# A change to a kernel

A Trainium2 kernel in Tile for eight cores. Each change is traced through the code before it is run; then its result is given, and at the end why.

## The inputs

From the reference program:

~~~python
kernel_name = 'mk_recurrent_d1_jaxref_r2_4894c2'
_drawn_inputs = setup_float32
def setup_float32(seed: int=0):
    np.random.seed(seed)
    _w = jnp.asarray
    def _L0_attn_setup():
        import jax, jax.numpy as jnp
        import numpy as np
        LN_EPS = 1e-05
        key = jax.random.key(0)
        ks = jax.random.split(key, 5)
        B, S, E, H = (4, 512, 512, 16)
        sd = E ** (-0.5)
        return {'x': jax.random.normal(ks[0], (B, S, E), jnp.float32), 'Wq': jax.random.normal(ks[1], (E, E), jnp.float32) * sd, 'Wk': jax.random.normal(ks[2], (E, E), jnp.float32) * sd, 'Wv': jax.random.normal(ks[3], (E, E), jnp.float32) * sd, 'bias_table': jax.random.normal(ks[4], (2 * S - 1, H), jnp.float32) * 0.02, 'ln_gamma': jnp.ones((E,), jnp.float32), 'ln_beta': jnp.zeros((E,), jnp.float32)}
    _L0_attn_in = _L0_attn_setup()
    def _L0_ffn_setup():
        import jax, jax.numpy as jnp
        import numpy as np
        import math
        BETA = 0.9
        THRESHOLD = 1.0
        NUM_STEPS = 5
        ALPHA = 2.0
        @jax.custom_vjp
        def spike_fn(u):
            return (u > 0).astype(u.dtype)
        def _spike_fwd(u):
            return (spike_fn(u), u)
        def _spike_bwd(u, g):
            s = jnp.pi / 2.0 * ALPHA * u
            return (g * (ALPHA / 2.0) / (1.0 + s * s),)
        spike_fn.defvjp(_spike_fwd, _spike_bwd)
        key = jax.random.key(0)
        k1, k2, k3 = jax.random.split(key, 3)
        n_embd = 512
        x = jax.random.normal(k1, (4, 1024, n_embd), dtype=jnp.float32)
        W_fc = jax.random.normal(k2, (4 * n_embd, n_embd), dtype=jnp.float32) / math.sqrt(n_embd)
        W_proj = jax.random.normal(k3, (n_embd, 4 * n_embd), dtype=jnp.float32) / math.sqrt(4 * n_embd)
        return {'x': x, 'W_fc': W_fc, 'W_proj': W_proj}
    _L0_ffn_in = _L0_ffn_setup()
    _d = {'L0_attn_x': _L0_attn_in['x'], 'L0_attn_Wq': _L0_attn_in['Wq'], 'L0_attn_Wk': _L0_attn_in['Wk'], 'L0_attn_Wv': _L0_attn_in['Wv'], 'L0_attn_bias_table': _L0_attn_in['bias_table'], 'L0_attn_ln_gamma': _L0_attn_in['ln_gamma'], 'L0_attn_ln_beta': _L0_attn_in['ln_beta'], 'L0_ffn_W_fc': _L0_ffn_in['W_fc'], 'L0_ffn_W_proj': _L0_ffn_in['W_proj']}
    _x0 = _d['L0_attn_x']
    _d['L0_attn_x'] = jax.random.normal(jax.random.fold_in(jax.random.key(0), 1), (8, 1024, 512), dtype=_x0.dtype)
    del _x0
    return _d
def setup_float32(seed=0):
    import zlib
    import numpy as np
    out = dict(_drawn_inputs(seed))
    spreads = {'L0_attn_ln_gamma': (1.0, 0.2), 'L0_attn_ln_beta': (0.0, 0.1)}
    factors = {'L0_attn_Wq': 6.036, 'L0_attn_Wk': 5.863}
    for name, (base, spread) in spreads.items():
        noise = np.random.default_rng([zlib.crc32(name.encode()), seed]).standard_normal(out[name].shape)
        drawn = base * np.exp(spread * noise) if base else spread * noise
        out[name] = jnp.asarray(drawn.astype(out[name].dtype))
    for name, factor in factors.items():
        out[name] = (out[name] * factor).astype(out[name].dtype)
    return out
def setup_inputs():
    return {k: jnp.asarray(v).astype(jnp.bfloat16) for k, v in setup_float32(0).items()}
~~~

## The kernel

This version passes the check below.

~~~python
import contextlib
from collections import deque
import numpy as np
import concourse.bass as bass
import concourse.tile as tile
from concourse import mybir
from concourse.masks import make_identity
BF = mybir.dt.bfloat16
F32 = mybir.dt.float32
I32 = mybir.dt.int32
U16 = mybir.dt.uint16
AF = mybir.ActivationFunctionType
ALU = mybir.AluOpType
PSUM = bass.MemoryType.PSUM
DRAM = bass.MemoryType.DRAM
S, E, H, D, F = 1024, 512, 16, 32, 2048
NB, EK, FT = 8, 4, 16
SCALE = E ** -0.5
LN_EPS = 1e-5
SHIFT = 4.0
SUM_LO, SUM_HI = 1e-30, 1e30
XW = 1152
TABW = 1280
ENGINES = [getattr(mybir.EngineType, e) for e in ("PE", "DVE", "Activation", "Pool", "SP")]
MESH = ("core_a", "core_b", "hbm")
def input_shard_spec():
    return {
        "L0_attn_x": (MESH, None, None),
        "L0_attn_Wq": (("core_a", "core_b"), "hbm"),
        "L0_attn_Wk": (("core_a", "core_b"), "hbm"),
        "L0_attn_Wv": (("core_a", "core_b"), "hbm"),
        "L0_ffn_W_fc": (MESH, None),
        "L0_ffn_W_proj": (None, MESH),
    }
def _spike_count(y):
    mem = np.float32(0.0)
    count = 0
    for _ in range(5):
        reset = np.float32(1.0) if mem - np.float32(1.0) > 0 else np.float32(0.0)
        mem = np.float32(np.float32(np.float32(0.9) * mem) + y) - reset
        count += int(mem - np.float32(1.0) > 0)
    return count
def _bf16(v):
    bits = np.asarray([v], np.float32).view(np.uint32)
    return ((bits + 0x8000) & 0xFFFF0000).astype(np.uint32).view(np.float32)[0]
def _spike_thresholds():
    found = []
    for k in range(1, 6):
        lo, hi = np.float32(0.0), np.float32(2.0)
        while np.nextafter(lo, hi) < hi:
            mid = np.float32((lo + hi) / np.float32(2.0))
            if _spike_count(mid) >= k:
                hi = mid
            else:
                lo = mid
        found.append(float(lo))
    return found
def kernel(tc, ins, outs):
    nc = tc.nc
    out = outs[0]
    x_in = ins["L0_attn_x"]
    groups = [list(range(8))]
    thresholds = _spike_thresholds()
    rises = []
    levels = [(k / 5.0) / (1.0 + np.exp(-k / 5.0)) for k in range(1, 6)]
    for level in levels:
        rises.append(float(_bf16(level - sum(rises))))
    with contextlib.ExitStack() as stack:
        pool = lambda name, bufs, **kw: stack.enter_context(tc.tile_pool(name=name, bufs=bufs, **kw))
        const = pool("const", 1)
        small = pool("small", 8)
        work = pool("work", 2)
        ppool = pool("p", 26)
        xtoep = pool("xtoep", 2)
        gat = pool("gat", 2)
        dram = pool("dram", 1, space=DRAM)
        sc_pool = pool("sc", 3, space=PSUM)
        misc_pool = pool("misc", 2, space=PSUM)
        def misc(shape, dt=F32):
            return misc_pool.tile(shape, dt, name="misc", tag="misc")
        x_sb = const.tile([128, NB, E], BF, name="x_sb")
        wsh = ppool.tile([128, 3, 256], BF, name="wsh", tag="p")
        for i, nm in enumerate("kqv"):
            nc.scalar.dma_start(out=wsh[:, i, :], in_=ins["L0_attn_W" + nm][:, :])
        for t in range(0, NB, 2):
            nc.sync.dma_start(out=x_sb[:, t:t + 2, :], in_=x_in[0, t * 128:(t + 2) * 128, :].rearrange("(a p) c -> p a c", p=128))
        tab = work.tile([128, 8, H], BF, name="tab", tag="tab", bufs=1)
        rows = 2 * 512 - 1
        nc.sync.dma_start(out=tab[:, 0:7, :], in_=ins["L0_attn_bias_table"][0:896, :].rearrange("(a p) h -> p a h", p=128))
        nc.sync.dma_start(out=tab[0:127, 7, :], in_=ins["L0_attn_bias_table"][896:rows, :])
        fsh = ppool.tile([128, 2, 512], BF, name="fsh", tag="p")
        nc.sync.dma_start(out=fsh[:], in_=ins["L0_ffn_W_fc"][:, :].rearrange("(i p) c -> p i c", p=128))
        psh = ppool.tile([128, 4, 256], BF, name="psh", tag="p")
        nc.sync.dma_start(out=psh[:], in_=ins["L0_ffn_W_proj"][:, :].rearrange("(a p) c -> p a c", p=128))
        gamma = const.tile([128, E], BF, name="gamma")
        beta = const.tile([128, E], BF, name="beta")
        for t, nm in ((gamma, "gamma"), (beta, "beta")):
            nc.sync.dma_start(out=t[:], in_=ins["L0_attn_ln_" + nm][:].unsqueeze(0).broadcast_to([128, E]))
        head = tc.manual_schedule(engines={mybir.EngineType.PE, mybir.EngineType.DVE, mybir.EngineType.Activation})
        head.__enter__()
        ident = const.tile([128, 128], BF, name="ident")
        make_identity(nc, ident[:])
        nexpo = const.tile([128, 1], F32, name="nexpo")
        nc.gpsimd.memset(nexpo[:], -0.5)
        flip = const.tile([128, 128], BF, name="flip")
        negone = const.tile([128, 128], BF, name="negone")
        nc.vector.memset(negone[:], -1.0 / D)
        blk = const.tile([128, 128], BF, name="blk")
        nc.vector.memset(blk[:], 0.0)
        for j in range(4):
            nc.vector.memset(blk[32 * j:32 * j + 32, 32 * j:32 * j + 32], 1.0)
        onecol = const.tile([128, 1], BF, name="onecol")
        nc.vector.memset(onecol[:], 1.0)
        def gather(dst, src):
            with tc.collective(replica_groups=groups, shared_outs=[dst], sems=1) as cc:
                (recv,) = cc.sems
                inc = cc.remote_dma_broadcast_einops(dst, src, remote_sem=recv, repeat="R p f -> S p R f")
                cc.wait_inc(recv, inc, acquire=[dst])
        wq_all = gat.tile([128, 6144], BF, name="wq_all", tag="big")
        wmine = ppool.tile([128, 3, 2, 128], BF, name="wmine", tag="p")
        ps = misc([128, 3, 2, 128], BF)
        for i in range(3):
            for j in range(2):
                nc.tensor.transpose(ps[:, i, j, :], wsh[:, i, j * 128:(j + 1) * 128], ident[:])
            if i == 1:
                nc.scalar.copy(wmine[:, 0:2], ps[:, 0:2])
        nc.scalar.copy(wmine[:, 2], ps[:, 2])
        wkq = wq_all[:, 0:4096].rearrange("p (r f) -> p r f", r=8)
        wv = wq_all[:, 4096:6144].rearrange("p (r f) -> p r f", r=8)
        gather(wkq, wmine[:, 0:2].rearrange("p i j c -> p (i j c)"))
        gather(wv, wmine[:, 2].rearrange("p j c -> p (j c)"))
        kqview = wkq.rearrange("p (a b) (i j c) -> p a b i j c", b=2, i=2, j=2)
        vview = wv.rearrange("p (a b) (j c) -> p a b j c", b=2, j=2)
        def wqkv(nm, g, e):
            return kqview[:, g, e // 2, "kq".index(nm), e % 2, :]
        xnT = const.tile([128, EK, S], BF, name="xnT")
        o_bias = const.tile([128, NB, E], BF, name="o_bias")
        xnR = o_bias[:].rearrange("p (e a) c -> p e (a c)", e=EK)
        def moments(src):
            st = small.tile([128, 6], F32, name="st", tag="st")
            nc.vector.bn_stats(st[:], src)
            return st
        def aggregate(st):
            mv = small.tile([128, 2], F32, name="mv", tag="mv")
            nc.vector.bn_aggr(mv[:], st[:])
            return mv
        def inv_std(mv):
            rstd = small.tile([128, 1], F32, name="rstd", tag="rstd")
            nc.vector.tensor_scalar(rstd[:], mv[:, 1:2], LN_EPS, None, op0=ALU.add)
            nc.gpsimd.tensor_tensor(rstd[:], rstd[:], nexpo[:], op=ALU.pow)
            return rstd
        def norm_in(t, mv, rstd):
            xn = work.tile([128, E], BF, name="xn", tag="xn")
            nc.vector.tensor_scalar(xn[:], x_sb[:, t, :], mv[:, 0:1], rstd[:], op0=ALU.subtract, op1=ALU.mult)
            cols = slice(t * 128, t * 128 + 128)
            ps = sc_pool.tile([128, EK, 128], F32, name="xr", tag="sc")
            for e in range(EK):
                nc.tensor.matmul(ps[:, e, :], xn[:, e * 128:(e + 1) * 128], flip[:], start=e == 0, stop=e == EK - 1)
            nc.scalar.copy(xnR[:, :, cols], ps[:])
            ps = misc([128, EK, 128], BF)
            for e in range(EK):
                nc.tensor.transpose(ps[:, e, :], xn[:, e * 128:(e + 1) * 128], ident[:])
            nc.scalar.copy(xnT[:, :, cols], ps[:])
        st, mvs, rst = {}, {}, {}
        def feed(t):
            if t < NB:
                st[t] = moments(x_sb[:, t, :])
            if t == 0:
                nc.vector.tensor_copy(flip[:], ident[:, ::-1])
            if 0 <= t - 1 < NB:
                mvs[t - 1] = aggregate(st[t - 1])
            if t >= 2:
                norm_in(t - 2, mvs[t - 2], rst[t - 2])
            if 0 <= t - 1 < NB:
                rst[t - 1] = inv_std(mvs[t - 1])
        for t in range(NB):
            feed(t)
        kT = const.tile([128, 4, S], BF, name="kT")
        qT = const.tile([128, 4, S], BF, name="qT")
        kvar = const.tile([128, 4], F32, name="kvar")
        SH = {}
        def proj_k(g):
            ssb = small.tile([128, 2], BF, name="ssb", tag="ssb")
            ss = small.tile([128, 2], F32, name="ss", tag="ss")
            for c in range(2):
                yield 1.05
                ps = misc([128, 512])
                for e in range(EK):
                    nc.tensor.matmul(ps[:], wqkv("k", g, e), xnR[:, e, c * 512:(c + 1) * 512], start=e == 0, stop=e == EK - 1)
                kc = kT[:, g, c * 512:(c + 1) * 512]
                junk = work.tile([128, 512], BF, name="qsq", tag="qsq")
                if g == 0 and c == 1:
                    nc.scalar.activation(junk[:], ps[:], AF.Square, accum_out=ss[:, c:c + 1])
                    nc.vector.tensor_copy(kc, ps[:])
                else:
                    nc.vector.tensor_copy(kc, ps[:])
                    nc.vector.scalar_tensor_tensor(junk[:], kc, 1.0, kc, op0=ALU.mult, op1=ALU.mult, accum_out=ss[:, c:c + 1])
                nc.vector.tensor_copy(ssb[:, c:c + 1], ss[:, c:c + 1])
            yield 0.1
            ps = misc([128, 1])
            for c in range(2):
                nc.tensor.matmul(ps[:], blk[:], ssb[:, c:c + 1], start=c == 0, stop=c == 1)
            nc.vector.tensor_scalar(kvar[:, g:g + 1], ps[:], SHIFT * SHIFT / (D * S), None, op0=ALU.mult)
        def proj_q(g, hf):
            yield 0.0
            yield 1.05
            cols = slice(hf * 512, hf * 512 + 512)
            ps = misc([128, 512])
            for e in range(EK):
                nc.tensor.matmul(ps[:], wqkv("q", g, e), xnT[:, e, cols], start=e == 0, stop=e == EK - 1)
            qsq = work.tile([128, 512], BF, name="qsq", tag="qsq")
            nc.vector.tensor_copy(qT[:, g, cols], ps[:])
            nc.vector.tensor_tensor(qsq[:], qT[:, g, cols], qT[:, g, cols], op=ALU.mult)
            yield 0.27
            ps2 = misc([128, 512])
            nc.tensor.matmul(ps2[:], blk[:], qsq[:], start=True, stop=True)
            sh = work.tile([128, 512], U16, name="shift", tag="shift", bufs=5)
            SH[(g, hf)] = sh[:].bitcast(BF)
            msq = work.tile([128, 512], BF, name="msq", tag="msq", bufs=1)
            nc.vector.tensor_scalar(msq[:], ps2[:], kvar[:, g:g + 1], None, op0=ALU.mult)
            half = work.tile([128, 512], U16, name="half", tag="half", bufs=1)
            nc.vector.tensor_scalar(half[:], msq[:].bitcast(U16), 1, None, op0=ALU.logical_shift_right)
            nc.vector.tensor_scalar(sh[:], half[:], float(0x1FBD), None, op0=ALU.add)
        V1 = const.tile([128, NB, H, 34], BF, name="V1")
        nc.gpsimd.memset(V1[:, :, :, 32:33], 1.0)
        def proj_v(tb):
            yield 1.05
            ps = misc([128, 512])
            for e in range(EK):
                nc.tensor.matmul(ps[:].rearrange("p (a c) -> p a c", a=4), xnR[:, e, tb * 128:(tb + 1) * 128],
                                 vview[:, :, e // 2, e % 2, :], start=e == 0, stop=e == EK - 1)
            nc.vector.tensor_copy(V1[:, tb, :, 0:32], ps[:].rearrange("p (h d) -> p h d", d=32))
        VP = []
        def prefix_v():
            yield 0.0
            Vp = gat.tile([128, NB - 1, E], BF, name="Vp", tag="big")
            VP.append(Vp)
            acc = ppool.tile([128, E], F32, name="vacc", tag="p")
            for i in range(7):
                v = V1[:, i, :, 0:32]
                av = acc[:].rearrange("p (h d) -> p h d", d=32)
                if i == 0:
                    nc.gpsimd.tensor_copy(av, v)
                else:
                    nc.gpsimd.tensor_tensor(av, av, v, op=ALU.add)
                nc.gpsimd.tensor_copy(Vp[:, i, :], acc[:])
        tabd = dram.tile([H, TABW], BF, name="tabd")
        def table():
            yield 0.6
            ps = misc([128, 8, 128], BF)
            for a in range(8):
                n = 128 if a < 7 else 127
                nc.tensor.transpose(ps[0:H, a, 0:n], tab[0:n, a, :], ident[0:n, 0:n])
            tabT = work.tile([H, TABW], BF, name="tabT", tag="tabT", bufs=1)
            flat = ps[0:H].rearrange("p a c -> p (a c)")
            nc.vector.tensor_copy(tabT[:, 0:rows], flat[:, 0:rows])
            nc.vector.tensor_copy(tabT[:, rows:TABW], flat[:, rows - 1:rows].broadcast_to([H, TABW - rows]))
            nc.sync.dma_start(out=tabd[:], in_=tabT[:])
        wfcT = const.tile([128, 8, EK * 256], BF, name="wfcT")
        wpT = const.tile([128, 8, 2 * E], BF, name="wpT")
        def share_fc():
            yield 1.0
            mine = ppool.tile([128, EK, 2, 128], BF, name="fmine", tag="p")
            for i in range(2):
                ps = misc([128, EK, 128], BF)
                for e in range(EK):
                    nc.tensor.transpose(ps[:, e, :], fsh[:, i, e * 128:(e + 1) * 128], ident[:])
                nc.vector.tensor_copy(mine[:, :, i, :], ps[:])
            gather(wfcT[:], mine[:].rearrange("p e i c -> p (e i c)"))
        def share_proj():
            yield 1.0
            mine = ppool.tile([128, 2, 4, 128], BF, name="pmine", tag="p")
            for i in range(2):
                ps = misc([128, 4, 128], BF)
                for a in range(4):
                    nc.tensor.transpose(ps[:, a, :], psh[:, a, i * 128:(i + 1) * 128], ident[:])
                nc.vector.tensor_copy(mine[:, i, :, :], ps[:])
            gather(wpT[:], mine[:].rearrange("p i a c -> p (i a c)"))
        o_sb = const.tile([128, NB, E], BF, name="o_sb")
        started = set()
        CHUNKS = [(0, 4), (4, 2), (6, 1), (7, 1)]
        LAST = NB - 1
        def heads_of(t, pr, sb0, nsb, npr=1):
            return t[:, sb0:sb0 + nsb, pr * 64:(pr + npr) * 64]
        def bias_pair(pr):
            ps = None
            for jj in range(2):
                h = pr * 2 + jj
                xt = xtoep.tile([128, XW], BF, name="xt", tag="xt")
                src = bass.AP(tabd.tensor, tabd.offset + h * TABW, [[1, 128], [1, XW]])
                nc.sync.dma_start(out=xt[:], in_=src)
                yield 0.9
                if jj == 0:
                    ps = misc([128, NB, 2, 32])
                for dd in range(0, -8, -1):
                    nb = NB + dd
                    nc.tensor.matmul(ps[:, 0:nb, jj, :], xt[:, (dd + 7) * 128:(dd + 8) * 128], V1[:, -dd:NB, h, 0:32],
                                     start=dd == 0, stop=False)
                nc.tensor.matmul(ps[:, 1:NB, jj, :], xt[:, 1024:1152], VP[0][:, :, h * 32:h * 32 + 32], start=False, stop=True)
            nc.vector.tensor_copy(o_bias[:, :, pr * 64:pr * 64 + 64], ps[:].rearrange("p s j d -> p s (j d)"))
            started.add(pr)
            for c, (sb0, nsb) in enumerate(CHUNKS):
                if (pr, c) in started:
                    ov = heads_of(o_sb, pr, sb0, nsb)
                    nc.gpsimd.tensor_tensor(ov, ov, heads_of(o_bias, pr, sb0, nsb), op=ALU.add)
        P = {}
        def burst(c, g, b):
            sb0, nsb = CHUNKS[c]
            hf, w, n = sb0 // 4, nsb * 128, 4 // nsb
            off = sb0 * 128 - hf * 512
            pp = [ppool.tile([128, 2, 512], BF, name="p", tag="p") for _ in range(2)]
            sc = [sc_pool.tile([128, 2, 512], F32, name="sc", tag="sc") for _ in range(2)]
            for i in range(n):
                tb = b * n + i
                P[(c, g, tb)] = [(p, i * w) for p in pp]
                for j in range(4):
                    r = slice(32 * j, 32 * j + 32)
                    nc.tensor.matmul(sc[j // 2][:, j % 2, i * w:(i + 1) * w], kT[r, g, tb * 128:(tb + 1) * 128],
                                     qT[r, g, sb0 * 128:sb0 * 128 + w], start=i == 0, stop=False, tile_position=(32 * j, 0))
            for j in range(4):
                r = slice(32 * j, 32 * j + 32)
                nc.tensor.matmul(sc[j // 2][:, j % 2, :].rearrange("p (n w) -> p n w", n=n), negone[r, :],
                                 SH[(g, hf)][r, off:off + w].unsqueeze(1).broadcast_to([32, n, w]),
                                 start=False, stop=True, tile_position=(32 * j, 0))
            for i in range(2):
                nc.scalar.activation(pp[i][:], sc[i][:], AF.Exp, scale=SCALE)
        rsum = const.tile([128, H, NB], F32, name="rsum")
        def pv(c, g, part, parts, late=False):
            sb0, nsb = CHUNKS[c]
            nh = 4 // parts
            h0 = g * 4 + part * nh
            ps = None
            for jj in range(nh):
                if jj * nsb % 4 == 0:
                    yield 0.85
                if ps is None:
                    ps = misc([128, nh, nsb, 33])
                j = part * nh + jj
                for sb in range(nsb):
                    for tb in range(NB):
                        p, o = P[(c, g, tb)][j // 2]
                        nc.tensor.matmul(ps[:, jj, sb, :], p[:, j % 2, o + sb * 128:o + (sb + 1) * 128], V1[:, tb, g * 4 + j, 0:33],
                                         start=tb == 0, stop=tb == NB - 1)
            rs = rsum[:, h0:h0 + nh, sb0:sb0 + nsb]
            nc.vector.tensor_copy(rs, ps[:, :, :, 32])
            rcp = small.tile([128, nh, nsb], F32, name="rcp", tag="rcp")
            nc.vector.reciprocal(rcp[:], rs)
            rb = rcp[:].unsqueeze(3).broadcast_to([128, nh, nsb, 32])
            prs = list(range(h0 // 2, (h0 + nh) // 2))
            ov = heads_of(o_sb, prs[0], sb0, nsb, len(prs)).rearrange("p s (j d) -> p j s d", j=nh)
            if all(pr in started for pr in prs):
                bv = heads_of(o_bias, prs[0], sb0, nsb, len(prs)).rearrange("p s (j d) -> p j s d", j=nh)
                tmp = work.tile([128, nh, nsb, 32], F32, name="tmp", tag="tmp")
                nc.vector.tensor_tensor(tmp[:], ps[:, :, :, 0:32], rb, op=ALU.mult)
                (nc.vector if late else nc.gpsimd).tensor_tensor(ov, bv, tmp[:], op=ALU.add)
            else:
                assert not any(pr in started for pr in prs)
                nc.vector.tensor_tensor(ov, ps[:, :, :, 0:32], rb, op=ALU.mult)
            for pr in prs:
                started.add((pr, c))
            if sb0 == LAST:
                nc.vector.bn_stats(last_st[:, g, :], o_sb[:, LAST, g * 128:g * 128 + 128])
        last_st = const.tile([128, 4, 6], F32, name="last_st")
        hT = {}
        def fc(hf, ft):
            yield 1.05
            if ft % 2 == 0:
                hT[(hf, ft // 2)] = ppool.tile([128, 2, 512], BF, name="hT", tag="p")
            ps = misc([128, 512])
            for e in range(EK):
                nc.tensor.matmul(ps[:], wfcT[:, ft // 2, e * 256 + (ft % 2) * 128:e * 256 + (ft % 2) * 128 + 128],
                                 xnT[:, e, hf * 512:hf * 512 + 512], start=e == 0, stop=e == EK - 1)
            u = work.tile([128, 512], BF, name="u", tag="u")
            dst = hT[(hf, ft // 2)][:, ft % 2, :]
            if hf == 1 and ft % 2 == 0:
                nc.scalar.activation(u[:], ps[:], AF.Relu)
                nc.vector.tensor_tensor(dst, u[:], u[:], op=ALU.mult)
            else:
                nc.vector.tensor_scalar(u[:], ps[:], 0.0, None, op0=ALU.max)
                (nc.vector if hf else nc.gpsimd).tensor_tensor(dst, u[:], u[:], op=ALU.mult)
        G = {}
        def proj(hf, tt):
            ps = None
            for ft in range(FT):
                if ft % 4 == 0:
                    yield 1.05
                if ps is None:
                    ps = misc([128, 512])
                nc.tensor.matmul(ps[:], hT[(hf, ft // 2)][:, ft % 2, tt * 128:(tt + 1) * 128],
                                 wpT[:, ft // 2, (ft % 2) * E:(ft % 2 + 1) * E], start=ft == 0, stop=ft == FT - 1)
            y = ppool.tile([128, 512], F32, name="y", tag="p")
            nc.scalar.copy(y[:], ps[:])
            t = hf * 4 + tt
            if t == LAST - 1:
                passed = [ppool.tile([128, 2, 512], BF, name="passed", tag="p") for _ in range(3)]
                G[t] = [passed[k // 2][:, k % 2, :] for k in range(5)]
                for k in range(5):
                    nc.vector.tensor_scalar(G[t][k], y[:], thresholds[k], rises[k], op0=ALU.is_gt, op1=ALU.mult)
            else:
                gt = work.tile([128, E], BF, name="g", tag="g", bufs=4)
                spikes(y[:], gt[:], 512)
                G[t] = gt
                waiting.append(t)
                finish_waiting()
        def add_steps(m, n):
            ps = sc_pool.tile([128, n], F32, name="sc", tag="sc")
            for k in range(5):
                nc.tensor.matmul(ps[:], ident[:], m[k], start=k == 0, stop=k == 4)
            return ps
        def finished(sb):
            gt = G.pop(sb)
            mv = aggregate(moments(o_sb[:, sb, :]))
            rstd = inv_std(mv)
            z = work.tile([128, E], BF, name="z", tag="z")
            fin = gat.tile([128, E], BF, name="fin", tag="fin")
            nc.vector.tensor_scalar(z[:], o_sb[:, sb, :], mv[:, 0:1], rstd[:], op0=ALU.subtract, op1=ALU.mult)
            nc.vector.tensor_tensor(z[:], z[:], gamma[:], op=ALU.mult)
            nc.vector.tensor_tensor(z[:], z[:], beta[:], op=ALU.add)
            nc.vector.tensor_tensor(z[:], z[:], gt[:], op=ALU.mult)
            nc.vector.tensor_tensor(fin[:], z[:], x_sb[:, sb, :], op=ALU.add)
            return fin
        def landing():
            return (spare.pop() if spare else big_tile())[:, 0:8 * E].rearrange("p (r c) -> p r c", r=8)
        def store(sb, every):
            nc.sync.dma_start(out=out[:, sb * 128:(sb + 1) * 128, :].rearrange("r p e -> p r e"), in_=every)
        def finish(sb):
            fin = finished(sb)
            every = landing()
            gather(every, fin[:])
            store(sb, every)
        def spikes(y, gt, n):
            nc.vector.tensor_scalar(gt, y, thresholds[0], float(levels[0]), op0=ALU.is_gt, op1=ALU.mult)
            for k in range(1, 5):
                lv = work.tile([128, 512], BF, name="lv", tag="lv")
                nc.vector.tensor_scalar(lv[:, 0:n], y, thresholds[k], float(levels[k]), op0=ALU.is_gt, op1=ALU.mult)
                nc.vector.tensor_tensor(gt, gt, lv[:, 0:n], op=ALU.max)
        def last_norm(mv, rstd, z):
            nc.vector.tensor_scalar(z[:], o_sb[:, LAST, :], mv[:, 0:1], rstd[:], op0=ALU.subtract, op1=ALU.mult)
            nc.vector.tensor_tensor(z[:], z[:], gamma[:], op=ALU.mult)
            nc.vector.tensor_tensor(z[:], z[:], beta[:], op=ALU.add)
        def last_tiles(prev, c):
            hf, tt = divmod(LAST, 4)
            G[LAST - 1] = add_steps(G[LAST - 1], E)
            fin_a = finished(LAST - 1)
            free = wfcT[:].rearrange("p a b -> p (a b)")
            every_a = free[:, 0:8 * E].rearrange("p (r c) -> p r c", r=8)
            every_b = free[:, 8 * E:16 * E].rearrange("p (i r c) -> p i r c", i=2, r=8)
            big = big_tile()
            fin = gat.tile([128, E], BF, name="fin", tag="fin")
            z = work.tile([128, E], BF, name="z", tag="z")
            y = ppool.tile([128, 512], F32, name="y", tag="p")
            cols = [slice(i * 256, i * 256 + 256) for i in range(2)]
            g = {}
            def merge(i):
                t = work.tile([128, 512], BF, name="lv", tag="lv")
                nc.vector.tensor_tensor(t[:, 0:256], z[:, cols[i]], g[i], op=ALU.mult)
                nc.vector.tensor_tensor(fin[:, cols[i]], t[:, 0:256], x_sb[:, LAST, cols[i]], op=ALU.add)
            def proj_half(i):
                ps = misc([128, 256])
                for ft in range(FT):
                    a = (ft % 2) * E + i * 256
                    nc.tensor.matmul(ps[:], hT[(hf, ft // 2)][:, ft % 2, tt * 128:(tt + 1) * 128],
                                     wpT[:, ft // 2, a:a + 256], start=ft == 0, stop=ft == FT - 1)
                nc.scalar.copy(y[:, cols[i]], ps[:])
            def steps(i):
                m = ppool.tile([128, 5, 256], BF, name="steps", tag="steps", bufs=2)
                for k in range(5):
                    nc.vector.tensor_scalar(m[:, k, :], y[:, cols[i]], thresholds[k], rises[k], op0=ALU.is_gt, op1=ALU.mult)
                return [m[:, k, :] for k in range(5)]
            with tc.collective(replica_groups=groups, shared_outs=[every_a, every_b], sems=3) as cc:
                def send(k, dst, src):
                    return cc.remote_dma_broadcast_einops(dst, src, remote_sem=cc.sems[k], repeat="R p f -> S p R f")
                inc = send(2, every_a, fin_a[:])
                run(pv(*prev, 0, 1, late=True))
                low = check_sums(c)
                proj_half(0)
                proj_half(1)
                count = count_rows(low)
                cc.wait_inc(cc.sems[2], inc, acquire=[every_a])
                store(LAST - 1, every_a)
                mv = aggregate(last_st)
                rstd = inv_std(mv)
                m = steps(0)
                g[0] = add_steps(m, 256)[:]
                last_norm(mv, rstd, z)
                flag = make_flag(count)
                bad = load_flag(flag, c)
                with tc.If(bad > 0, preferred_fallthrough_block=True, label=f"sums{c}"):
                    true_max_attention(c, big)
                    mv = aggregate(moments(o_sb[:, LAST, :]))
                    last_norm(mv, inv_std(mv), z)
                m = steps(1)
                g[1] = add_steps(m, 256)[:]
                incs = []
                for i in range(2):
                    merge(i)
                    incs.append(send(i, every_b[:, i], fin[:, cols[i]]))
                for i in range(2):
                    cc.wait_inc(cc.sems[i], incs[i], acquire=[every_b[:, i]])
            for i in range(2):
                nc.sync.dma_start(out=out[:, LAST * 128:(LAST + 1) * 128, cols[i]].rearrange("r p e -> p r e"), in_=every_b[:, i])
        def check_sums(c):
            sb0, nsb = CHUNKS[c]
            ok = work.tile([128, H, nsb], F32, name="ok", tag="ok", bufs=1)
            rs = rsum[:, :, sb0:sb0 + nsb]
            nc.vector.tensor_scalar(ok[:], rs, SUM_LO, None, op0=ALU.is_ge)
            nc.vector.scalar_tensor_tensor(ok[:], rs, SUM_HI, ok[:], op0=ALU.is_le, op1=ALU.mult)
            low = small.tile([128, 1], BF, name="low", tag="low", bufs=1)
            nc.vector.tensor_reduce(low[:], ok[:], axis=mybir.AxisListType.XY, op=ALU.min)
            return low
        def read_check(low):
            return make_flag(count_rows(low))
        def count_rows(low):
            ps = misc([1, 1])
            nc.tensor.matmul(ps[:], low[:], onecol[:], start=True, stop=True)
            return ps
        def make_flag(ps):
            flag = small.tile([1, 1], I32, name="flag", tag="flag", bufs=2)
            nc.vector.tensor_scalar(flag[:], ps[:], 127.5, None, op0=ALU.is_lt)
            return flag
        def load_flag(flag, c):
            bad = nc.values_load(flag[0:1, 0:1], min_val=0, max_val=1)
            tc.mark_branch_hint_location(f"sums{c}", bad, engines=ENGINES)
            return bad
        spare = []
        def big_tile():
            return gat.tile([128, 6144], BF, name="big", tag="big")
        def fall_back(bad, c):
            big = big_tile()
            spare.append(big)
            with tc.If(bad > 0, preferred_fallthrough_block=True, label=f"sums{c}"):
                true_max_attention(c, big)
            checked.add(c)
            finish_waiting()
        def true_max_attention(c, slow):
            with tc.For_i(CHUNKS[c][0], sum(CHUNKS[c]), 1) as sb:
                with tc.For_i(0, 4, 1) as g:
                    qs, ks = slow[:, 0:128], slow[:, 128:1152]
                    p, pT = (slow[:, a:a + 1024].rearrange("p (a c) -> p a c", a=2) for a in (1152, 2176))
                    vs = slow[:, 3200:3200 + NB * 4 * 34].rearrange("p (t h d) -> p t h d", t=NB, h=4)
                    on = slow[:, 4288:4416]
                    sc = sc_pool.tile([128, 2, 512], F32, name="sc", tag="sc")
                    aux = sc_pool.tile([128, 1024], F32, name="aux", tag="sc")
                    ps_slow = aux[:, 0:256].bitcast(BF).rearrange("p (i c) -> p i c", i=4)
                    acc = aux[:, 512:545]
                    nc.vector.tensor_copy(qs, qT[:, bass.ds(g, 1), bass.ds(sb * 128, 128)].rearrange("p g c -> p (g c)"))
                    nc.vector.tensor_copy(ks, kT[:, bass.ds(g, 1), :].rearrange("p g c -> p (g c)"))
                    nc.vector.tensor_copy(vs[:, :, :, 0:33], V1[:, :, bass.ds(g * 4, 4), 0:33])
                    for j in range(4):
                        r = slice(32 * j, 32 * j + 32)
                        for i in range(2):
                            nc.tensor.matmul(sc[:, i, :], qs[r, :], ks[r, i * 512:(i + 1) * 512],
                                             start=True, stop=True, tile_position=(32 * j, 0))
                        mx = small.tile([128, 1], F32, name="mx", tag="mx", bufs=1)
                        nc.vector.tensor_reduce(mx[:], sc[:].rearrange("p a c -> p (a c)"), axis=mybir.AxisListType.X, op=ALU.max)
                        nc.vector.tensor_scalar(mx[:], mx[:], -SCALE, None, op0=ALU.mult)
                        nc.scalar.activation(p, sc[:], AF.Exp, scale=SCALE, bias=mx[:])
                        for i in range(2):
                            for k in range(4):
                                nc.tensor.transpose(ps_slow[:, k, :], p[:, i, k * 128:(k + 1) * 128], ident[:])
                            nc.vector.tensor_copy(pT[:, i, :], ps_slow.rearrange("p i c -> p (i c)"))
                        for tb in range(NB):
                            nc.tensor.matmul(acc, pT[:, tb // 4, (tb % 4) * 128:(tb % 4 + 1) * 128], vs[:, tb, j, 0:33],
                                             start=tb == 0, stop=tb == NB - 1)
                        rc = small.tile([128, 1], F32, name="rc", tag="rc", bufs=1)
                        nc.vector.reciprocal(rc[:], acc[:, 32:33])
                        nc.vector.tensor_scalar(on[:, 32 * j:32 * j + 32], acc[:, 0:32], rc[:], None, op0=ALU.mult)
                    sl = (slice(None), bass.ds(sb, 1), bass.ds(g * 128, 128))
                    nc.vector.tensor_tensor(o_sb[sl].rearrange("p s d -> p (s d)"), on, o_bias[sl].rearrange("p s d -> p (s d)"), op=ALU.add)
        def run(gen):
            for _ in gen:
                pass
        waiting = []
        checked = set()
        def chunk_of(sb):
            return next(c for c, (a, n) in enumerate(CHUNKS) if a <= sb < a + n)
        def finish_waiting():
            while waiting and chunk_of(waiting[0]) in checked:
                finish(waiting.pop(0))
        class Filler:
            def __init__(self):
                self.items = deque()
                self.cost = None
                self.gen = None
            def add(self, gen, front=False):
                (self.items.appendleft if front else self.items.append)(gen)
            def spend(self, credit):
                while True:
                    if self.gen is None:
                        if not self.items:
                            return 0.0
                        self.gen = self.items.popleft()
                        self.cost = next(self.gen, None)
                    if self.cost is not None and credit < self.cost * 0.6:
                        return credit
                    if self.cost is not None:
                        credit -= self.cost
                        self.cost = next(self.gen, None)
                    if self.cost is None:
                        self.gen = None
        def weave(*gens):
            live = list(gens)
            pending = [next(g, None) for g in live]
            while any(p is not None for p in pending):
                for i, g in enumerate(live):
                    if pending[i] is not None:
                        yield pending[i]
                        pending[i] = next(g, None)
        def seq(*gens):
            for g in gens:
                yield from g
        def step(gen, n=1):
            for _ in range(n):
                next(gen, None)
        head.__exit__(None, None, None)
        order = tc.manual_schedule(engines={mybir.EngineType.PE})
        order.__enter__()
        k0, q0 = proj_k(0), proj_q(0, 0)
        step(k0)
        step(q0, 2)
        step(k0)
        feed(NB)
        step(q0)
        feed(NB + 1)
        step(k0)
        run(k0)
        run(q0)
        run(proj_v(0))
        run(proj_v(1))
        fill = Filler()
        fill.add(share_fc())
        fill.add(share_proj())
        fill.add(weave(proj_k(1), proj_q(1, 0), seq(*[proj_v(tb) for tb in range(2, 5)])))
        fill.add(weave(proj_k(2), proj_q(2, 0), seq(*[proj_v(tb) for tb in range(5, 8)])))
        fill.add(prefix_v())
        fill.add(table())
        fill.add(weave(proj_k(3), proj_q(3, 0), seq(fc(0, 0), fc(0, 1), fc(0, 2))))
        for g in range(4):
            fill.add(weave(proj_q(g, 1), seq(fc(0, 3 + 3 * g), fc(0, 4 + 3 * g))))
            fill.add(bias_pair(2 * g))
            fill.add(fc(0, 5 + 3 * g))
            fill.add(bias_pair(2 * g + 1))
        fill.add(fc(0, 15))
        for tt in range(4):
            fill.add(proj(0, tt))
        for ft in range(FT):
            fill.add(fc(1, ft))
        for tt in range(3):
            fill.add(proj(1, tt))
        credit = 0.0
        prev = None
        pending = None
        for c, (sb0, nsb) in enumerate(CHUNKS):
            for g in range(4):
                attn = iter(())
                for b in range(2 * nsb):
                    burst(c, g, b)
                    if b == 0 and prev is not None:
                        parts = max(1, CHUNKS[prev[0]][1] // 2)
                        attn = seq(*[pv(*prev, i, parts, prev[0] == 3) for i in range(parts)])
                    credit += 2.05
                    for _ in range(2 if b == 0 else 1):
                        cost = next(attn, None)
                        credit -= cost or 0.0
                    slot = 2 * nsb * g + b
                    if pending is not None:
                        if slot == 1:
                            if nsb < 4:
                                run(attn)
                            low = check_sums(pending)
                        if slot == 3:
                            flag = read_check(low)
                        if slot == 5:
                            assert all(pr in started for pr in range(8))
                            fall_back(load_flag(flag, pending), pending)
                            pending = None
                    credit = fill.spend(credit)
                run(attn)
                prev = (c, g)
            pending = c
        fill.spend(1e9)
        order.__exit__(None, None, None)
        tail = tc.manual_schedule(engines={mybir.EngineType.PE, mybir.EngineType.DVE, mybir.EngineType.Pool, mybir.EngineType.Activation})
        tail.__enter__()
        last_tiles(prev, pending)
        tail.__exit__(None, None, None)
~~~

## The check

Each version is built for the chip and then run in the instruction-level simulator with its race detector on. The run must end, and the outputs must be finite and agree with the reference within bounds. A version can fail by a data race, a semaphore race, a deadlock, NaN or inf, wrong values, a read of memory that it has not written, or a refusal by the build. The simulator fills memory that was never written with NaN and refuses most reads of bytes that still belong to an earlier tile. Tile gives a tile its slot at its first write; tiles of one tag take their slots in the order in which the code first writes them, while other ready work may be reordered; a deadlock over slots is found when the kernel is built.

## Change 1, to the kernel above

~~~diff
--- before.py
+++ after.py
@@ -407,15 +407,19 @@
             for k in range(5):
                 nc.tensor.matmul(ps[:], ident[:], m[k], start=k == 0, stop=k == 4)
             return ps
-        def finished(sb):
-            gt = G.pop(sb)
+        Z = {}
+        def normed(sb):
             mv = aggregate(moments(o_sb[:, sb, :]))
             rstd = inv_std(mv)
-            z = work.tile([128, E], BF, name="z", tag="z")
-            fin = gat.tile([128, E], BF, name="fin", tag="fin")
+            z = ppool.tile([128, E], BF, name="z", tag="p") if sb == LAST - 1 else work.tile([128, E], BF, name="z", tag="z")
             nc.vector.tensor_scalar(z[:], o_sb[:, sb, :], mv[:, 0:1], rstd[:], op0=ALU.subtract, op1=ALU.mult)
             nc.vector.tensor_tensor(z[:], z[:], gamma[:], op=ALU.mult)
             nc.vector.tensor_tensor(z[:], z[:], beta[:], op=ALU.add)
+            return z
+        def finished(sb):
+            gt = G.pop(sb)
+            z = Z.pop(sb, None) or normed(sb)
+            fin = gat.tile([128, E], BF, name="fin", tag="fin")
             nc.vector.tensor_tensor(z[:], z[:], gt[:], op=ALU.mult)
             nc.vector.tensor_tensor(fin[:], z[:], x_sb[:, sb, :], op=ALU.add)
             return fin
@@ -484,17 +488,18 @@
                 g[0] = add_steps(m, 256)[:]
                 last_norm(mv, rstd, z)
                 flag = make_flag(count)
+                merge(0)
+                m = steps(1)
+                g[1] = add_steps(m, 256)[:]
                 bad = load_flag(flag, c)
                 with tc.If(bad > 0, preferred_fallthrough_block=True, label=f"sums{c}"):
                     true_max_attention(c, big)
                     mv = aggregate(moments(o_sb[:, LAST, :]))
                     last_norm(mv, inv_std(mv), z)
-                m = steps(1)
-                g[1] = add_steps(m, 256)[:]
-                incs = []
-                for i in range(2):
-                    merge(i)
-                    incs.append(send(i, every_b[:, i], fin[:, cols[i]]))
+                    merge(0)
+                incs = [send(0, every_b[:, 0], fin[:, cols[0]])]
+                merge(1)
+                incs.append(send(1, every_b[:, 1], fin[:, cols[1]]))
                 for i in range(2):
                     cc.wait_inc(cc.sems[i], incs[i], acquire=[every_b[:, i]])
             for i in range(2):
@@ -531,6 +536,8 @@
             with tc.If(bad > 0, preferred_fallthrough_block=True, label=f"sums{c}"):
                 true_max_attention(c, big)
             checked.add(c)
+            if c == chunk_of(LAST - 1):
+                Z[LAST - 1] = normed(LAST - 1)
             finish_waiting()
         def true_max_attention(c, slow):
             with tc.For_i(CHUNKS[c][0], sum(CHUNKS[c]), 1) as sb:
~~~

### Trace

1. The hunks in order.
 - Hunk 1: `finished` is split. `normed(sb)` does the LayerNorm of `o_sb[:, sb, :]`. For `sb == LAST - 1` its `z` comes from `ppool` tag "p", otherwise from `work` tag "z". `finished` takes `Z.pop(sb, None) or normed(sb)`.
 - Hunk 2, in `last_tiles`: `merge(0)`, `steps(1)` and `g[1] = add_steps(m, 256)[:]` move ahead of `load_flag` and the `If`. A second `merge(0)` ends the `If` body. After it come send 0, `merge(1)`, send 1. Tags touched: PSUM "sc", "steps", "lv", and tiles `fin` and `z`.
 - Hunk 3: `fall_back` stores `Z[LAST - 1] = normed(LAST - 1)` when `c == chunk_of(LAST - 1)`.

2. Hunk 3, when it runs. `LAST - 1` is 6 and CHUNKS[2] is (6, 1), so `chunk_of(6)` is 2. `pending` is 2 during chunk 3, whose slots are 2*1*g + b, from 0 to 7; slot 5 is g=2, b=1. Is `o_sb[:, 6, :]` complete by then? The last pv of chunk 2, (2,3), is started at slot 0 and drained by `run(attn)`, at the latest before `check_sums(2)` at slot 1. The bias adds are covered by `assert all(pr in started ...)`. The `If` of `fall_back` that may rewrite row 6 is traced before `normed`. Later pv work in chunk 3 writes row 7 only. The bytes are final, and Tile tracks the dependency.

3. Does the "p" tile for `z` overfill 26 slots? It is 1 KiB inside a slot sized by [128, 2, 512] bf16, so no byte is added. It lives from slot 5 of chunk 3 to `finished(6)`. Beside it a generous count is eight `hT` of half 1, four P tiles of the current group, four of the previous one, three `passed` and two `y`: 21, with `z` 22. The `hT` of half 0 precede half 1 in the filler queue and have been consumed once half-1 projections run. If the filler lags so that few half-1 `hT` exist, half-0 tiles stand in their place. No cycle appears here.

4. Hunk 1, the operands. `Z.pop(sb, None) or normed(sb)` takes the truth value of a tile object. The printed lines do not define it; if it were false, `normed(6)` would run again over the same final `o_sb` and give the same values. The multiply by `gt` reads the PSUM tile from `add_steps(G[6], E)` as its only PSUM input, with `z` in SBUF, which the Trainium skill's PSUM page allows on VectorE. For tiles 4 and 5, `normed` takes the `work` tile as before.

5. Hunk 2, the values when the branch is not taken. `last_norm(mv, rstd, z)` writes `z`; `merge(0)` reads `z[:, 0:256]`, `g[0]` and `x_sb`, and writes `fin[:, 0:256]`. `steps(1)` reads `y[:, 256:512]`, written by `proj_half(1)`. Send 0 follows the `If`, then `merge(1)` and send 1. Each value has a writer under its own name before its read.

6. The values when the branch is taken. `true_max_attention` rewrites `o_sb` row 7, `last_norm` rewrites `z`, and the inner `merge(0)` rewrites `fin[:, 0:256]`. `merge(1)` reads the new `z`. Nothing has been sent from `fin` before the `If`, so no remote copy holds the old half. The semaphores are also as before: send 0 on `cc.sems[0]`, send 1 on `cc.sems[1]`, the earlier send on `cc.sems[2]`.

7. SBUF tags in hunk 2. "steps" has bufs=2: `steps(0)` and `steps(1)` hold one each, even together. "lv" has 2 slots; each `merge` writes and consumes its own tile, so the one inside the `If` finds a slot.

8. PSUM tag "sc". `sc_pool` has 3 slots. The largest tile of the tag is [128, 2, 512] F32, 4 KiB per partition or two banks, so the pool takes six banks and `misc` the other two. `add_steps` takes `sc_pool.tile([128, n], F32, name="sc", tag="sc")`, one whole slot even for n=256. Question: which "sc" tiles are live across the `If`?
 - `add_steps(G[LAST - 1], E)` is last read in `finished(LAST - 1)`, before the collective, so it can be released.
 - `g[0]` was already live across the `If` before the change, because `merge(0)` came after it. It still is, because the inner `merge(0)` reads `g[0]` at the end of the body.
 - `g[1]` was written after the `If` before the change. Now it is written before the `If` and read by `merge(1)` after it.
 Two of three slots are therefore held on entry.

9. Needs inside the `If`. Each trip of the g loop takes `sc = sc_pool.tile([128, 2, 512], ..., tag="sc")` and `aux = sc_pool.tile([128, 1024], ..., tag="sc")`. Can these two share one slot in turn? For j=0 the scores go to `sc`, `nc.scalar.activation(p, sc[:], ...)` reads them, then the transposes write `ps_slow`, a view of `aux`. For j=1 the scores are written to the same `sc` again, and this repeats to j=3. So `sc` is live past the first write of `aux`, and `aux` is live to the last `acc` read. Both are needed at once.

10. The sum. Before the change: `g[0]`, `sc`, `aux` = 3 of 3, an exact fit. After it: `g[0]`, `g[1]`, `sc`, `aux` = 4 of 3. `sc` gets the third slot. The first transpose into `aux` needs a release.

11. Can an earlier tile be released in time? `g[0]` ends with the inner `merge(0)`, which needs `z` from `last_norm`, which needs `moments(o_sb[:, LAST, :])`, which follows the loop that writes `aux`. `g[1]` ends with `merge(1)`, after the `If`, and it too reads the rewritten `z`. `sc` ends with j=3's activation, behind the `aux` transposes of j=0. All three releases lie behind the write of `aux`. Reordering cannot help: an `If` is scheduled as a unit, so `merge(1)` cannot enter it, and the tail is in a manual schedule for PE, DVE, Pool and Activation.

12. Is the branch only a runtime matter, so that not taking it would hide this? The slots of the tiles in the body are assigned when the kernel is built, whether or not `bad` is ever 1. The cycle is met there on every input.

13. Weighing. The early `normed` and the resend order hold. The one fault is slot demand on "sc": moving `g[1]` ahead of the `If`, while the new inner `merge(0)` keeps `g[0]` alive, leaves one slot for a body that needs two. No release can precede the wait. The forecast is a deadlock over PSUM slots, reported by the build.

Verdict before the run: it deadlocks (chance of passing: 3 in 100).

### Result

The version deadlocked.

~~~text
concourse.bass_interp.DeadlockException: Deadlock detected!
Tile sc_4481 (needed by I-4456, BassTileConditionalBlock from kernel.py::495) is waiting for a slot of tag 'sc' (without tag= or offset=, a tile's tag is its name) of pool 'sc' (bufs=3); only 2 of that tag's slots are held (by sc_4411, sc_4431), but this control-flow block can't start until as many are free as its body uses.
If the tiles on a line above must be live at the same time, raise bufs= for their tag or give some of them another tag.
Core 0, ins I-4608, InstRemoteDMABroadcastHostgenTriggerAnt from kernel.py::476 deadlocked waiting for instruction I-4607, InstTensorTensor from kernel.py::461 to complete in instruction I-4608
Core 0, ins I-4608, InstRemoteDMABroadcastHostgenTriggerAnt from kernel.py::476 deadlocked waiting for instruction I-4456, BassTileConditionalBlock from kernel.py::495 to start in instruction I-4608
Core 0, ins I-4610, InstTensorTensor from kernel.py::460 deadlocked waiting for instruction I-4604, InstTensorTensor from kernel.py::444 to complete in instruction I-4610
Core 0, ins I-4610, InstTensorTensor from kernel.py::460 deadlocked waiting for instruction I-4456, BassTileConditionalBlock from kernel.py::495 to start in instruction I-4610
Core 0, ins I-4610, InstTensorTensor from kernel.py::460 deadlocked waiting for instruction I-4606, InstTensorTensor from kernel.py::460 to start in instruction I-4610
Core 0, ins I-4611, InstTensorTensor from kernel.py::461 deadlocked waiting for instruction I-4610, InstTensorTensor from kernel.py::460 to complete in instruction I-4611
Core 0, ins I-4612, InstRemoteDMABroadcastHostgenTriggerAnt from kernel.py::476 deadlocked waiting for instruction I-4611, InstTensorTensor from kernel.py::461 to complete in instruction I-4612
Core 0, ins I-4612, InstRemoteDMABroadcastHostgenTriggerAnt from kernel.py::476 deadlocked waiting for instruction I-4608, InstRemoteDMABroadcastHostgenTriggerAnt from kernel.py::476 to start in instruction I-4612
[cut]
~~~

## Trying a fix

Step 10 found it: `sc_4411` and `sc_4431` are likely `g[0]` and `g[1]`, two of `bufs=3`, so block I-4456, needing `sc_4481` and likely `aux`, finds one free slot. `g[1]` needs another home; the body leaves tag "misc" unused. The message is cut.

~~~diff
--- before.py
+++ after.py
@@ -403,6 +403,7 @@
                 waiting.append(t)
                 finish_waiting()
-        def add_steps(m, n):
-            ps = sc_pool.tile([128, n], F32, name="sc", tag="sc")
+        def add_steps(m, n, ps=None):
+            if ps is None:
+                ps = sc_pool.tile([128, n], F32, name="sc", tag="sc")
             for k in range(5):
                 nc.tensor.matmul(ps[:], ident[:], m[k], start=k == 0, stop=k == 4)
@@ -491,5 +492,5 @@
                 merge(0)
                 m = steps(1)
-                g[1] = add_steps(m, 256)[:]
+                g[1] = add_steps(m, 256, misc([128, 256]))[:]
                 bad = load_flag(flag, c)
                 with tc.If(bad > 0, preferred_fallthrough_block=True, label=f"sums{c}"):
~~~

On entry to the `If` only `g[0]` holds an "sc" slot, which leaves the two that the body needs. The new risk is tag "misc" with two slots: both `proj_half` tiles are copied out earlier, `count` is read by `make_flag`, and `g[1]` takes 1 KiB of a 2 KiB slot. Nothing later needs "misc". A fault hidden behind the deadlock, such as one from the early `z` in tag "p", remains possible but unlikely. Chance of passing: 90 in 100.

The patched version passed the check.

The run confirms that one "sc" slot fewer held across the block is enough, and that "misc" has room; it was not run on a chip. The patch cures the fault and keeps every move of the change. It gives up one of the two "misc" slots until `merge(1)`, which nothing later claims. Moving `g[0]` to "misc" instead would give the same sum. The taken branch and the early `normed` were not tested alone.

## Why change 1 failed

The message states the deciding rule: the control-flow block "can't start until as many are free as its body uses". The demand of the body is therefore counted before any instruction in it runs. In the passing kernel `steps(1)` and its `add_steps` stood after the `If`, so only `g[0]` was held across the block: 1 + 2 = 3, exactly `bufs=3`.

On a chip. The build stops while the instructions are being ordered, so no program exists and nothing reaches a chip.

The trace in hindsight. Step 10 decided it, and steps 9 and 11 supplied the liveness of `sc` and `aux` and the missing release.

Two steps misplace the wait. Step 10 says "`sc` gets the third slot. The first transpose into `aux` needs a release"; by the message the block itself cannot start until both slots are free. Step 11 repeats it with "behind the write of `aux`": nothing in the body begins.

Step 3's count of 21 "p" tiles was an estimate. The patched version keeps the early `z` in tag "p" and passes, so no deadlock over that tag remains. Step 4's doubt about the truth value of a tile stays open: either outcome gives the same values, and the pass does not tell them apart.

To carry over. When a tile's write is moved ahead of a Tile `If` and a reader of it stays inside the block, or after it and unable to run ahead of it (it reads what the body writes, or a manual schedule fixes the order), add that tile to every other tile of its tag that is still held when the block starts, because such a reader remains, and to the number of slots the body uses for its own tiles, and compare the sum with `bufs`.
